# A change to a kernel

A Trainium2 kernel in Tile for eight cores. Each change is traced through the code before it is run; then its result is given, and at the end why.

## The inputs

From the reference program:

~~~python
kernel_name = 'mk_perceiver_d1_seqx_r4_3a2d67'
~~~

The reference program's inputs, by name, type and shape, before any split over the cores:

~~~text
x: bfloat16 [64, 64, 256]
ctx_1024: bfloat16 [64, 256, 256]
L0_xattn_Wq: bfloat16 [256, 256]
L0_xattn_bq: bfloat16 [256]
L0_xattn_Wk: bfloat16 [256, 256]
L0_xattn_bk: bfloat16 [256]
L0_xattn_Wv: bfloat16 [256, 256]
L0_xattn_bv: bfloat16 [256]
L0_xattn_Wo: bfloat16 [256, 256]
L0_xattn_bo: bfloat16 [256]
L0_attn_w_qkv: bfloat16 [256, 768]
L0_attn_b_qkv: bfloat16 [768]
L0_attn_w_out: bfloat16 [256, 256]
L0_attn_b_out: bfloat16 [256]
L0_ffn_w_gate: bfloat16 [1024, 256]
L0_ffn_w_up: bfloat16 [1024, 256]
L0_ffn_w_down: bfloat16 [256, 1024]
~~~

## The kernel

This version passes the check below.

~~~python
from concourse import mybir, bass
import concourse.tile as tile
from concourse.masks import make_identity
BF = mybir.dt.bfloat16
F16 = mybir.dt.float16
F32 = mybir.dt.float32
AF = mybir.ActivationFunctionType
OP = mybir.AluOpType
AX = mybir.AxisListType
PSUM = bass.MemoryType.PSUM
MAGIC = 1536.0
NEG = -1.0e38
EPS = 1e-5
CORES = [list(range(8))]
def input_shard_spec():
    a = ("core_a", "core_b", "hbm")
    return {
        "x": (a, None, None),
        "ctx_1024": (a, None, None),
        "L0_ffn_w_gate": (a, None),
        "L0_ffn_w_up": (a, None),
        "L0_ffn_w_down": (None, a),
    }
def kernel(tc, ins, outs):
    nc = tc.nc
    with (
        tc.tile_pool(name="cst", bufs=1) as cst,
        tc.tile_pool(name="big", bufs=1) as big,
        tc.tile_pool(name="wk", bufs=2) as wk,
        tc.tile_pool(name="psS", bufs=2, space=PSUM) as psS,
        tc.tile_pool(name="psA", bufs=2, space=PSUM) as psA,
        tc.tile_pool(name="psC", bufs=2, space=PSUM) as psC,
    ):
        nc.scalar.preload_act_table_set("exp_and_others")
        x_sb = cst.tile([128, 4, 256], BF, name="x_sb")
        cT = cst.tile([128, 2, 2048], BF, name="cT")
        wT = cst.tile([128, 4, 2, 256], BF, name="wT")
        wqkv = cst.tile([128, 2, 768], BF, name="wqkv")
        wout = cst.tile([128, 2, 256], BF, name="wout")
        brow = cst.tile([12, 128], BF, name="brow")
        bo_b = cst.tile([128, 2, 256], BF, name="bo_b")
        wgu = cst.tile([128, 2, 256], BF, name="wgu")
        wdn = cst.tile([128, 2, 128], BF, name="wdn")
        def rows(ap):
            return ap.rearrange("(c p) f -> p c f", p=128)
        cv = ins["ctx_1024"][:, :, :].rearrange("b t f -> (b t) f")
        xv = rows(ins["x"][:, :, :].rearrange("b t f -> (b t) f"))
        ld = nc.sync.dma_start
        def ldw(i):
            n = ["Wq", "Wk", "Wv", "Wo"][i]
            nc.sync.dma_start_transpose(out=wT[:, i], in_=ins["L0_xattn_" + n][:, :])
        def ldc(g):
            nc.sync.dma_start_transpose(out=cT[:, :, 512 * g : 512 * g + 512], in_=cv[512 * g : 512 * g + 512, :])
        lda = nc.scalar.dma_start
        lda(out=x_sb[:], in_=xv)
        for i, (n, k) in enumerate([("L0_xattn_bq", 2), ("L0_xattn_bk", 2), ("L0_xattn_bv", 2), ("L0_attn_b_qkv", 6)]):
            lda(out=brow[2 * i : 2 * i + k, :], in_=ins[n][:].rearrange("(c p) -> c p", p=128))
        ldw(1)
        ldc(0)
        ldw(0)
        ldw(2)
        ldc(1)
        ldc(2)
        ldw(3)
        ldc(3)
        lda(out=wgu[:, 0], in_=ins["L0_ffn_w_gate"][:, :])
        lda(out=wgu[:, 1], in_=ins["L0_ffn_w_up"][:, :])
        lda(out=wdn[:], in_=rows(ins["L0_ffn_w_down"][:, :]))
        for i, n in enumerate(["L0_xattn_bo", "L0_attn_b_out"]):
            ld(out=bo_b[:, i], in_=ins[n][:].unsqueeze(0).to_broadcast([128, 256]))
        ld(out=wqkv[:], in_=rows(ins["L0_attn_w_qkv"][:, :]))
        ld(out=wout[:], in_=rows(ins["L0_attn_w_out"][:, :]))
        ident = cst.tile([128, 128], BF, name="ident")
        make_identity(nc, ident[:])
        ident16 = cst.tile([128, 128], F16, name="ident16")
        nc.vector.tensor_copy(ident16[:], ident[:])
        ones = cst.tile([128, 128], F32, name="ones")
        nc.vector.memset(ones[:], 1.0)
        mask8 = cst.tile([128, 8], F32, name="mask8")
        nc.vector.tensor_reduce(mask8[:], ident[:].rearrange("p (h e) -> p h e", e=16), axis=AX.X, op=OP.add)
        mask2 = cst.tile([128, 2], F32, name="mask2")
        nc.vector.tensor_reduce(mask2[:], mask8[:].rearrange("p (j h) -> p h j", h=2), axis=AX.X, op=OP.add)
        magic = cst.tile([128, 1], F32, name="magic")
        nc.vector.memset(magic[:], MAGIC)
        mhalf = cst.tile([128, 4], F32, name="mhalf")
        nc.vector.memset(mhalf[:], -0.5)
        vaug = big.tile([128, 16, 16, 17], BF, name="vaug")
        nc.vector.memset(vaug[:, :, :, 16:17], 1.0)
        vaug2 = big.tile([128, 4, 16, 17], BF, name="vaug2")
        nc.vector.memset(vaug2[:, :, :, 16:17], 1.0)
        def ln_stats(src, n, nm):
            st = wk.tile([128, n, 6], F32, name="st" + nm)
            mv = wk.tile([128, n, 2], F32, name="mv" + nm)
            ve = wk.tile([128, n], F32, name="ve" + nm)
            rs = wk.tile([128, n], F32, name="rs" + nm)
            for i in range(n):
                nc.vector.bn_stats(st[:, i], src[:, i])
            for i in range(n):
                nc.vector.bn_aggr(mv[:, i], st[:, i])
            nc.vector.tensor_scalar(ve[:], mv[:, :, 1], EPS, None, op0=OP.add)
            nc.gpsimd.tensor_tensor(rs[:], ve[:], mhalf[:, 0:n], op=OP.pow)
            return mv, rs
        def ln_T(src, n, dst, nm, pool):
            mv, rs = ln_stats(src, n, nm)
            xn = wk.tile([128, n, 256], BF, name="xn" + nm)
            for i in range(n):
                nc.vector.tensor_scalar(
                    xn[:, i], src[:, i], mv[:, i, 0:1], rs[:, i : i + 1], op0=OP.subtract, op1=OP.mult
                )
            pt = pool.tile([128, 2, n * 128], BF, name="pt" + nm, tag="m")
            for i in range(n):
                for c in range(2):
                    nc.tensor.transpose(pt[:, c, i * 128 : i * 128 + 128], xn[:, i, c * 128 : c * 128 + 128], ident[:])
            nc.vector.tensor_copy(dst, pt[:])
        bias = cst.tile([128, 12], F32, name="bias")
        BQ, BK, BV, BQ2, BK2, BV2 = 0, 2, 4, 6, 8, 10
        xnT = big.tile([128, 2, 512], BF, name="xnT")
        qbd = big.tile([128, 2, 2, 512], BF, name="qbd")
        kT = big.tile([128, 2, 2048], BF, name="kT")
        rec_all = big.tile([128, 16, 8], F32, name="rec_all")
        xb = big.tile([128, 4, 256], F32, name="xb")
        x1 = big.tile([128, 4, 256], F32, name="x1")
        x1b = big.tile([128, 4, 256], F32, name="x1b")
        x2 = big.tile([128, 4, 256], F32, name="x2")
        mine = big.tile([128, 4, 256], BF, name="mine")
        orow = cst.tile([128, 2, 256], F32, name="orow")
        bmask = cst.tile([128, 4, 2], F32, name="bmask")
        def q_blocks(dst, P, col, eng):
            for h in range(2):
                if eng is nc.vector:
                    eng.tensor_scalar(
                        dst[:, h], P, bias[:, col : col + 1], mask2[:, h : h + 1], op0=OP.add, op1=OP.mult
                    )
                else:
                    c = col if col < 2 else col - 4
                    eng.activation(
                        dst[:, h], P, AF.Identity, bias=bmask[:, c, h : h + 1], scale=mask2[:, h : h + 1]
                    )
        def prologue():
            ln_T(x_sb, 4, xnT[:], "a", psC)
            pb = psC.tile([128, 12], BF, name="pb", tag="m")
            nc.tensor.transpose(pb[:], brow[:], ident[0:12, 0:12])
            nc.vector.tensor_copy(bias[:], pb[:])
            for i, c in enumerate((0, 6)):
                nc.vector.tensor_tensor(
                    bmask[:, 2 * i : 2 * i + 2],
                    bias[:, c : c + 2].unsqueeze(2).to_broadcast([128, 2, 2]),
                    mask2[:].unsqueeze(1).to_broadcast([128, 2, 2]),
                    op=OP.mult,
                )
        def out_bias(i):
            W, bcol = ((wT[:, 3], BV), (wout, BV2))[i]
            bv_b = cst.tile([128, 2, 128], BF, name=f"bv_b{i}")
            for hg in range(2):
                nc.vector.tensor_scalar(bv_b[:, hg], ones[:], bias[:, bcol + hg : bcol + hg + 1], None, op0=OP.mult)
            pr = psC.tile([128, 256], F32, name="pr", tag="m")
            for hg in range(2):
                nc.tensor.matmul(pr[:], bv_b[:, hg], W[:, hg], start=hg == 0, stop=hg == 1)
            nc.vector.tensor_tensor(orow[:, i], pr[:], bo_b[:, i], op=OP.add)
        def q_proj(t0, n):
            for hg in range(2):
                pq = psC.tile([128, n], F32, name="pq", tag="m")
                for ic in range(2):
                    nc.tensor.matmul(
                        pq[:], wT[:, 0, ic, hg * 128 : hg * 128 + 128], xnT[:, ic, t0 : t0 + n], start=ic == 0, stop=ic == 1
                    )
                q_blocks(qbd[:, hg, :, t0 : t0 + n], pq[:], BQ + hg, nc.vector if hg == 0 else nc.scalar)
        cneg = cst.tile([128, 8, 64], BF, name="cneg")
        def add_rows():
            nc.gpsimd.memset(cneg[:], 0.0)
            for hf in range(2):
                nc.gpsimd.affine_select(
                    out=cneg[64 * hf : 64 * hf + 64],
                    in_=cneg[64 * hf : 64 * hf + 64],
                    compare_op=OP.is_ge,
                    fill=NEG,
                    base=0,
                    pattern=[[0, 8], [1, 64]],
                    channel_multiplier=-1,
                )
            for g in range(4):
                nc.gpsimd.tensor_tensor(xb[:, g], x_sb[:, g], orow[:, 0], op=OP.add)
        def normalize(v, slot, nm):
            on = wk.tile([128, 2, 8, 16], BF, name="on" + nm)
            nc.vector.reciprocal(rec_all[:, slot : slot + 2], v[:, :, :, 16])
            nc.vector.tensor_tensor(
                on[:],
                v[:, :, :, 0:16],
                rec_all[:, slot : slot + 2].unsqueeze(3).to_broadcast([128, 2, 8, 16]),
                op=OP.mult,
            )
            return on
        def out_T(on, nm):
            pt = psC.tile([128, 2, 128], BF, name="po" + nm, tag="m")
            for b in range(2):
                nc.tensor.transpose(pt[:, b], on[:, b].rearrange("p i e -> p (i e)"), ident[:])
            oT = wk.tile([128, 2, 128], BF, name="oT" + nm)
            nc.vector.tensor_copy(
                oT[:].rearrange("p h (b q) -> p h b q", b=2), pt[:].rearrange("p b (h q) -> p h b q", h=2)
            )
            return oT
        eS = {}
        def xa(g):
            for hg in range(2):
                pk = psA.tile([128, 512], F32, name="pk", tag="m")
                for ic in range(2):
                    nc.tensor.matmul(
                        pk[:], wT[:, 1, ic, hg * 128 : hg * 128 + 128], cT[:, ic, g * 512 : g * 512 + 512], start=ic == 0, stop=ic == 1
                    )
                nc.vector.tensor_scalar(
                    kT[:, hg, g * 512 : g * 512 + 512], pk[:], bias[:, BK + hg : BK + hg + 1], None, op0=OP.add
                )
            for b in range(2):
                pv = psA.tile([128, 2, 256], F32, name="pv", tag="m")
                for kc in range(2):
                    for ic in range(2):
                        nc.tensor.matmul(
                            pv[:, kc],
                            cT[:, ic, (4 * g + 2 * b + kc) * 128 : (4 * g + 2 * b + kc) * 128 + 128],
                            wT[:, 2, ic],
                            start=ic == 0,
                            stop=ic == 1,
                        )
                c0 = 4 * g + 2 * b
                dst, src = vaug[:, c0 : c0 + 2, :, 0:16], pv[:].rearrange("p k (h e) -> p k h e", e=16)
                if b == 0:
                    nc.scalar.copy(dst, src)
                else:
                    nc.vector.tensor_copy(dst, src)
        def xs(g):
            for b in range(2):
                bb = 2 * g + b
                for jp in range(2):
                    s = psS.tile([128, 2, 2, 2, 2, 64], F32, name="s", tag="S")
                    for kc in range(2):
                        for hg in range(2):
                            for jj in range(2):
                                r = 64 * jp + 32 * jj
                                nc.tensor.matmul(
                                    s[:, jj, kc, hg],
                                    kT[r : r + 32, hg, bb * 256 + kc * 128 : bb * 256 + kc * 128 + 128],
                                    qbd[r : r + 32, hg, :, bb * 64 : bb * 64 + 64],
                                    start=True,
                                    stop=True,
                                    tile_position=(r, 0),
                                )
                    e = wk.tile([128, 2, 2, 2, 2, 64], BF, name="e", tag="e", bufs=16)
                    nc.scalar.activation(e[:], s[:], AF.Exp, scale=0.25)
                    eS[bb, jp] = e
        def xc(g):
            po = psC.tile([128, 2, 8, 17], F32, name="po", tag="m")
            for b in range(2):
                bb = 2 * g + b
                for i in range(8):
                    for hg in range(2):
                        for kc in range(2):
                            nc.tensor.matmul(
                                po[64 * hg : 64 * hg + 64, b, i],
                                eS[bb, i // 4][:, (i // 2) % 2, kc, hg, i % 2],
                                vaug[:, 2 * bb + kc, 8 * hg + i],
                                start=kc == 0,
                                stop=kc == 1,
                            )
            on = normalize(po, 2 * g, "x")
            oT = out_T(on, "x")
            pw = psC.tile([128, 256], F32, name="pw", tag="m")
            for hg in range(2):
                nc.tensor.matmul(pw[:], oT[:, hg], wT[:, 3, hg], start=hg == 0, stop=hg == 1)
            nc.vector.tensor_tensor(x1[:, g], pw[:], xb[:, g], op=OP.add)
            nc.gpsimd.tensor_tensor(x1b[:, g], x1[:, g], orow[:, 1], op=OP.add)
        st2 = {}
        def sa(hf):
            yT = wk.tile([128, 2, 256], BF, name="yT")
            ln_T(x1[:, 2 * hf : 2 * hf + 2], 2, yT[:], "b", psA)
            k2 = wk.tile([128, 2, 256], BF, name="k2")
            qb2 = wk.tile([128, 2, 2, 256], BF, name="qb2")
            def proj(dst, f):
                for ic in range(2):
                    nc.tensor.matmul(dst, wqkv[:, ic, f * 128 : f * 128 + 128], yT[:, ic], start=ic == 0, stop=ic == 1)
            for hg, eng in ((0, nc.vector), (1, nc.scalar)):
                p = psC.tile([128, 256], F32, name="pq2", tag="m")
                proj(p[:], hg)
                q_blocks(qb2[:, hg], p[:], BQ2 + hg, eng)
            for hg, eng in ((0, nc.vector), (1, nc.scalar)):
                p = psA.tile([128, 256], F32, name="pk2", tag="m")
                proj(p[:], 2 + hg)
                b_ = bias[:, BK2 + hg : BK2 + hg + 1]
                if eng is nc.vector:
                    nc.vector.tensor_scalar(k2[:, hg], p[:], b_, None, op0=OP.add)
                else:
                    nc.scalar.activation(k2[:, hg], p[:], AF.Identity, bias=b_)
            for g in range(2):
                pv = psA.tile([128, 256], F32, name="pv2", tag="m")
                for ic in range(2):
                    nc.tensor.matmul(
                        pv[:], yT[:, ic, g * 128 : g * 128 + 128], wqkv[:, ic, 512:768], start=ic == 0, stop=ic == 1
                    )
                nc.scalar.copy(vaug2[:, 2 * hf + g, :, 0:16], pv[:].rearrange("p (h e) -> p h e", e=16))
            st2[hf] = (k2, qb2)
        def ss(hf, jp):
            k2, qb2 = st2[hf]
            s = psS.tile([128, 2, 2, 2, 2, 64], F32, name="s2", tag="S")
            for jj in range(2):
                nc.tensor.matmul(
                    s[:, jj].rearrange("p g a h q -> p (g a h q)"), ident[:], cneg[:].rearrange("p h q -> p (h q)"),
                    start=True, stop=False, skip_group_check=True,
                )
            for g in range(2):
                for hg in range(2):
                    for b in range(2):
                        t0 = g * 128 + b * 64
                        for jj in range(2):
                            r = 64 * jp + 32 * jj
                            nc.tensor.matmul(
                                s[64 * b : 64 * b + 64, jj, g, hg],
                                k2[r : r + 32, hg, t0 : t0 + 64],
                                qb2[r : r + 32, hg, :, t0 : t0 + 64],
                                start=False,
                                stop=True,
                                skip_group_check=True,
                                tile_position=(r, 64 * b),
                            )
            e = wk.tile([128, 2, 2, 2, 2, 64], BF, name="e2", tag="e", bufs=16)
            nc.scalar.activation(e[:], s[:], AF.Exp, scale=0.25)
            st2[hf, jp] = e
        def sc(hf, g):
            t = 2 * hf + g
            po = psS.tile([128, 2, 512], F32, name="po2", tag="S")
            pov = po[:, :, 0:136].rearrange("p b (i e) -> p b i e", e=17)
            for i in range(8):
                for b in range(2):
                    for hg in range(2):
                        nc.tensor.matmul(
                            pov[64 * hg : 64 * hg + 64, b, i],
                            st2[hf, i // 4][64 * b : 64 * b + 64, (i // 2) % 2, g, hg, i % 2],
                            vaug2[64 * b : 64 * b + 64, t, 8 * hg + i],
                            start=True,
                            stop=True,
                        )
            on = normalize(pov, 8 + 2 * t, "s")
            oT = out_T(on, "s")
            pw = psC.tile([128, 256], F32, name="pw2", tag="m")
            for hg in range(2):
                nc.tensor.matmul(pw[:], oT[:, hg], wout[:, hg], start=hg == 0, stop=hg == 1)
            nc.vector.tensor_tensor(x2[:, t], pw[:], x1b[:, t], op=OP.add)
        wmean = cst.tile([128, 4], F32, name="wmean")
        wall = big.tile([128, 8, 6, 128], BF, name="wall")
        wv3 = [wgu[:, 0], wgu[:, 1], wdn[:].rearrange("p c f -> p (c f)")]
        wparts = cst.tile([128, 8, 4], F32, name="wparts")
        def wx1():
            wsum = cst.tile([128, 4], F32, name="wsum")
            nc.vector.memset(wsum[:], 0.0)
            for i, v in enumerate(wv3):
                junk = wk.tile([128, 256], BF, name="junk")
                nc.scalar.activation(junk[:], v, AF.Abs, accum_out=wsum[:, i : i + 1])
            psum_w = psC.tile([128, 4], F32, name="psum_w", tag="m")
            nc.tensor.matmul(psum_w[:], ones[:], wsum[:], start=True, stop=True)
            wpart = cst.tile([128, 4], F32, name="wpart")
            nc.vector.tensor_scalar(wparts[:, 0], xnT[:, 0, 0:4], 0.0, None, op0=OP.mult)
            nc.vector.tensor_copy(wpart[:], psum_w[:])
            with tc.collective(replica_groups=CORES, shared_outs=[wparts[:]], sems=1) as cc:
                (r0,) = cc.sems
                inc = cc.remote_dma_broadcast_einops(wparts[:], wpart[:], remote_sem=r0, repeat="R p c -> S p R c")
                cc.wait_inc(r0, inc, acquire=[wparts[:]])
        def wx2():
            winv = cst.tile([128, 4], F32, name="winv")
            nc.vector.tensor_reduce(wmean[:], wparts[:].rearrange("p r c -> p c r"), axis=AX.X, op=OP.add)
            nc.vector.tensor_scalar(wmean[:], wmean[:], 1.0 / 262144.0, EPS, op0=OP.mult, op1=OP.max)
            nc.vector.reciprocal(winv[:], wmean[:])
            tern = cst.tile([128, 6, 128], BF, name="tern")
            tpos = cst.tile([128, 6, 128], BF, name="tpos")
            tneg = cst.tile([128, 6, 128], BF, name="tneg")
            for i, v in enumerate(wv3):
                for t, thr, op in ((tpos, 0.5, OP.is_gt), (tneg, -0.5, OP.is_lt)):
                    nc.vector.tensor_scalar(
                        t[:, 2 * i : 2 * i + 2].rearrange("p c f -> p (c f)"),
                        v,
                        winv[:, i : i + 1],
                        thr,
                        op0=OP.mult,
                        op1=op,
                    )
            nc.vector.tensor_tensor(tern[:], tpos[:], tneg[:], op=OP.subtract)
            pt6 = psC.tile([128, 6, 128], BF, name="pt6", tag="m")
            for k in range(6):
                nc.tensor.transpose(pt6[:, k], tern[:, k], ident[:])
            wmine = cst.tile([128, 6, 128], BF, name="wmine")
            nc.vector.tensor_copy(wmine[:], pt6[:])
            with tc.collective(replica_groups=CORES, shared_outs=[wall[:]], sems=1) as cc:
                (r0,) = cc.sems
                inc = cc.remote_dma_broadcast_einops(wall[:], wmine[:], remote_sem=r0, repeat="R p k c -> S p R k c")
                cc.wait_inc(r0, inc, acquire=[wall[:]])
        fst = {}
        def fa(g):
            mx = wk.tile([128, 10], F32, name="mx", bufs=4)
            mv, rs = ln_stats(x2[:, g : g + 1], 1, "c")
            yc = wk.tile([128, 256], F32, name="yc")
            nc.vector.tensor_scalar(yc[:], x2[:, g], mv[:, 0, 0:1], None, op0=OP.subtract)
            nc.vector.tensor_reduce(mx[:, 0:1], yc[:], axis=AX.X, op=OP.max, apply_absolute_value=True)
            nc.vector.tensor_scalar(mx[:, 0:1], mx[:, 0:1], rs[:, 0:1], EPS, op0=OP.mult, op1=OP.max)
            nc.vector.reciprocal(mx[:, 1:2], mx[:, 0:1])
            nc.vector.tensor_scalar(mx[:, 1:2], mx[:, 1:2], rs[:, 0:1], 127.0, op0=OP.mult, op1=OP.mult)
            yi = wk.tile([128, 256], F16, name="yi")
            nc.vector.tensor_scalar(yi[:], yc[:], mx[:, 1:2], MAGIC, op0=OP.mult, op1=OP.add)
            nc.gpsimd.tensor_scalar(mx[:, 2:4], wmean[:, 0:2], mx[:, 0:1], 1.0 / 127.0, op0=OP.mult, op1=OP.mult)
            pt = psC.tile([128, 2, 128], F16, name="pty", tag="m")
            for c in range(2):
                nc.tensor.transpose(pt[:, c], yi[:, c * 128 : c * 128 + 128], ident16[:])
            yT = wk.tile([128, 2, 128], BF, name="yT3")
            nc.vector.tensor_scalar(yT[:], pt[:], MAGIC, 127.0, op0=OP.subtract, op1=OP.min)
            fst[g] = (mx, yT)
        def fb(g):
            mx, yT = fst[g]
            h = wk.tile([128, 1024], BF, name="h")
            for hf in range(2):
                p = psS.tile([128, 2, 512], F32, name="pgu", tag="S")
                for m in range(2):
                    for ic in range(2):
                        nc.tensor.matmul(
                            p[:, m],
                            yT[:, ic],
                            wall[:, 4 * hf : 4 * hf + 4, 2 * m + ic],
                            start=ic == 0,
                            stop=ic == 1,
                        )
                sg = wk.tile([128, 512], BF, name="sg")
                up = wk.tile([128, 512], BF, name="up")
                nc.scalar.activation(sg[:], p[:, 0], AF.Silu, scale=mx[:, 2:3])
                nc.scalar.copy(up[:], p[:, 1])
                nc.vector.tensor_tensor(h[:, hf * 512 : hf * 512 + 512], up[:], sg[:], op=OP.mult)
                nc.vector.tensor_reduce(
                    mx[:, 7 + hf : 8 + hf], h[:, hf * 512 : hf * 512 + 512], axis=AX.X, op=OP.max, apply_absolute_value=True
                )
            nc.vector.tensor_tensor(mx[:, 7:8], mx[:, 7:8], mx[:, 8:9], op=OP.max)
            nc.vector.tensor_scalar(mx[:, 4:5], mx[:, 7:8], mx[:, 3:4], EPS, op0=OP.mult, op1=OP.max)
            nc.vector.reciprocal(mx[:, 5:6], mx[:, 4:5])
            nc.vector.tensor_scalar(mx[:, 5:6], mx[:, 5:6], mx[:, 3:4], 127.0, op0=OP.mult, op1=OP.mult)
            hi = wk.tile([128, 1024], F16, name="hi")
            nc.scalar.activation(hi[:], h[:], AF.Identity, bias=magic[:], scale=mx[:, 5:6])
            nc.gpsimd.tensor_scalar(mx[:, 6:7], wmean[:, 2:3], mx[:, 4:5], 1.0 / 127.0, op0=OP.mult, op1=OP.mult)
            fst[g] = (mx, hi)
        def fc(g):
            mx, hi = fst[g]
            pth = psA.tile([128, 8, 128], F16, name="pth", tag="m")
            for c in range(8):
                nc.tensor.transpose(pth[:, c], hi[:, c * 128 : c * 128 + 128], ident16[:])
            hT = wk.tile([128, 8, 128], BF, name="hT")
            nc.vector.tensor_scalar(hT[:], pth[:], MAGIC, 127.0, op0=OP.subtract, op1=OP.min)
            py = psA.tile([128, 256], F32, name="py", tag="m")
            for c in range(8):
                nc.tensor.matmul(py[:], hT[:, c], wall[:, c, 4:6].rearrange("p k c -> p (k c)"), start=c == 0, stop=c == 7)
            nc.vector.scalar_tensor_tensor(mine[:, g], py[:], mx[:, 6:7], x2[:, g], op0=OP.mult, op1=OP.add)
        ov = outs[0][:, :, :].rearrange("b t f -> (b t) f").rearrange("(r c p) f -> c p r f", p=128, c=4)
        def send(g):
            ev = big.tile([128, 8, 256], BF, name=f"every{g}")
            with tc.collective(replica_groups=CORES, shared_outs=[ev[:]], sems=1) as cc:
                (r0,) = cc.sems
                inc = cc.remote_dma_broadcast_einops(ev[:], mine[:, g], remote_sem=r0, repeat="R p f -> S p R f")
                cc.wait_inc(r0, inc, acquire=[ev[:]])
            nc.sync.dma_start(out=ov[g], in_=ev[:])
        prologue()
        q_proj(0, 256)
        xa(0)
        xs(0)
        q_proj(256, 256)
        xa(1)
        wx1()
        out_bias(0)
        out_bias(1)
        add_rows()
        xs(1)
        xc(0)
        wx2()
        xa(2)
        xs(2)
        xc(1)
        xa(3)
        sa(0)
        xs(3)
        xc(2)
        ss(0, 0)
        ss(0, 1)
        xc(3)
        sa(1)
        sc(0, 0)
        sc(0, 1)
        ss(1, 0)
        ss(1, 1)
        fa(0)
        sc(1, 0)
        fa(1)
        sc(1, 1)
        fb(0)
        fa(2)
        fb(1)
        fa(3)
        fc(0)
        send(0)
        fb(2)
        fc(1)
        send(1)
        fb(3)
        fc(2)
        send(2)
        fc(3)
        send(3)
~~~

## The check

Each version is built for the chip and then run in the instruction-level simulator with its race detector on. The run must end, and the outputs must be finite and agree with the reference within bounds. A version can fail by a data race, a semaphore race, a deadlock, NaN or inf, wrong values, a read of memory that it has not written, or a refusal by the build. The simulator fills memory that was never written with NaN and refuses most reads of bytes that still belong to an earlier tile. Tile gives a tile its slot at its first write; tiles of one tag take their slots in the order in which the code first writes them, while other ready work may be reordered; a deadlock over slots is found when the kernel is built. The race detector takes semaphore waits and drains, with what follows from them, as order. Queue order serves between TensorE's matmuls and transposes, except in the row-tile case below; on another engine it does not order a compute instruction's write after an earlier compute instruction's read, whatever the distance. It also counts as data races, when nothing orders them, two engines on one PSUM bank and 32-partition quadrant, reads included; two matmuls from different row tiles of one tiling mode into one bank and quadrant; and two Pool instructions in which different Q7 cores both read or both write the same 16 partitions, the cores being counted from each operand's start partition. A wait on an engine's compute instruction covers its earlier compute instructions. Most reads of SBUF or PSUM bytes last written under another tensor's name are refused, padding included.

## Change 1, to the kernel above

~~~diff
--- before.py
+++ after.py
@@ -27,9 +27,9 @@
         tc.tile_pool(name="cst", bufs=1) as cst,
         tc.tile_pool(name="big", bufs=1) as big,
         tc.tile_pool(name="wk", bufs=2) as wk,
-        tc.tile_pool(name="psS", bufs=2, space=PSUM) as psS,
+        tc.tile_pool(name="psS", bufs=3, space=PSUM) as psS,
         tc.tile_pool(name="psA", bufs=2, space=PSUM) as psA,
-        tc.tile_pool(name="psC", bufs=2, space=PSUM) as psC,
+        tc.tile_pool(name="psC", bufs=3, space=PSUM) as psC,
     ):
         nc.scalar.preload_act_table_set("exp_and_others")
         x_sb = cst.tile([128, 4, 256], BF, name="x_sb")
@@ -86,8 +86,10 @@
         nc.vector.memset(mhalf[:], -0.5)
         vaug = big.tile([128, 16, 16, 17], BF, name="vaug")
         nc.vector.memset(vaug[:, :, :, 16:17], 1.0)
-        vaug2 = big.tile([128, 4, 16, 17], BF, name="vaug2")
-        nc.vector.memset(vaug2[:, :, :, 16:17], 1.0)
+        vaug2 = big.tile([128, 4, 16, 2, 17], BF, name="vaug2")
+        nc.gpsimd.memset(vaug2[:], 0.0)
+        for b in range(2):
+            nc.gpsimd.memset(vaug2[64 * b : 64 * b + 64, :, :, b, 16:17], 1.0)
         def ln_stats(src, n, nm):
             st = wk.tile([128, n, 6], F32, name="st" + nm)
             mv = wk.tile([128, n, 2], F32, name="mv" + nm)
@@ -227,26 +229,24 @@
                     nc.scalar.copy(dst, src)
                 else:
                     nc.vector.tensor_copy(dst, src)
-        def xs(g):
-            for b in range(2):
-                bb = 2 * g + b
-                for jp in range(2):
-                    s = psS.tile([128, 2, 2, 2, 2, 64], F32, name="s", tag="S")
-                    for kc in range(2):
-                        for hg in range(2):
-                            for jj in range(2):
-                                r = 64 * jp + 32 * jj
-                                nc.tensor.matmul(
-                                    s[:, jj, kc, hg],
-                                    kT[r : r + 32, hg, bb * 256 + kc * 128 : bb * 256 + kc * 128 + 128],
-                                    qbd[r : r + 32, hg, :, bb * 64 : bb * 64 + 64],
-                                    start=True,
-                                    stop=True,
-                                    tile_position=(r, 0),
-                                )
-                    e = wk.tile([128, 2, 2, 2, 2, 64], BF, name="e", tag="e", bufs=16)
-                    nc.scalar.activation(e[:], s[:], AF.Exp, scale=0.25)
-                    eS[bb, jp] = e
+        def xs(g, b):
+            bb = 2 * g + b
+            for j in range(4):
+                s = psS.tile([128, 2, 2, 2, 64], F32, name="s", tag="S")
+                r = 32 * j
+                for kc in range(2):
+                    for hg in range(2):
+                        nc.tensor.matmul(
+                            s[:, kc, hg],
+                            kT[r : r + 32, hg, bb * 256 + kc * 128 : bb * 256 + kc * 128 + 128],
+                            qbd[r : r + 32, hg, :, bb * 64 : bb * 64 + 64],
+                            start=True,
+                            stop=True,
+                            tile_position=(r, 0),
+                        )
+                e = wk.tile([128, 2, 2, 2, 64], BF, name="e", tag="e", bufs=24)
+                nc.scalar.activation(e[:], s[:], AF.Exp, scale=0.25)
+                eS[bb, j] = e
         def xc(g):
             po = psC.tile([128, 2, 8, 17], F32, name="po", tag="m")
             for b in range(2):
@@ -256,7 +256,7 @@
                         for kc in range(2):
                             nc.tensor.matmul(
                                 po[64 * hg : 64 * hg + 64, b, i],
-                                eS[bb, i // 4][:, (i // 2) % 2, kc, hg, i % 2],
+                                eS[bb, i // 2][:, kc, hg, i % 2],
                                 vaug[:, 2 * bb + kc, 8 * hg + i],
                                 start=kc == 0,
                                 stop=kc == 1,
@@ -295,49 +295,47 @@
                     nc.tensor.matmul(
                         pv[:], yT[:, ic, g * 128 : g * 128 + 128], wqkv[:, ic, 512:768], start=ic == 0, stop=ic == 1
                     )
-                nc.scalar.copy(vaug2[:, 2 * hf + g, :, 0:16], pv[:].rearrange("p (h e) -> p h e", e=16))
+                for b, eng in ((0, nc.scalar.copy), (1, nc.vector.tensor_copy)):
+                    r = slice(64 * b, 64 * b + 64)
+                    eng(vaug2[r, 2 * hf + g, :, b, 0:16], pv[r].rearrange("p (h e) -> p h e", e=16))
             st2[hf] = (k2, qb2)
-        def ss(hf, jp):
+        def ss(hf, j):
             k2, qb2 = st2[hf]
-            s = psS.tile([128, 2, 2, 2, 2, 64], F32, name="s2", tag="S")
-            for jj in range(2):
-                nc.tensor.matmul(
-                    s[:, jj].rearrange("p g a h q -> p (g a h q)"), ident[:], cneg[:].rearrange("p h q -> p (h q)"),
-                    start=True, stop=False, skip_group_check=True,
-                )
+            s = psC.tile([128, 2, 2, 2, 64], F32, name="s2", tag="m")
+            nc.tensor.matmul(
+                s[:].rearrange("p g a h q -> p (g a h q)"), ident[:], cneg[:].rearrange("p h q -> p (h q)"),
+                start=True, stop=False, skip_group_check=True,
+            )
+            r = 32 * j
             for g in range(2):
                 for hg in range(2):
                     for b in range(2):
                         t0 = g * 128 + b * 64
-                        for jj in range(2):
-                            r = 64 * jp + 32 * jj
-                            nc.tensor.matmul(
-                                s[64 * b : 64 * b + 64, jj, g, hg],
-                                k2[r : r + 32, hg, t0 : t0 + 64],
-                                qb2[r : r + 32, hg, :, t0 : t0 + 64],
-                                start=False,
-                                stop=True,
-                                skip_group_check=True,
-                                tile_position=(r, 64 * b),
-                            )
-            e = wk.tile([128, 2, 2, 2, 2, 64], BF, name="e2", tag="e", bufs=16)
+                        nc.tensor.matmul(
+                            s[64 * b : 64 * b + 64, g, hg],
+                            k2[r : r + 32, hg, t0 : t0 + 64],
+                            qb2[r : r + 32, hg, :, t0 : t0 + 64],
+                            start=False,
+                            stop=True,
+                            skip_group_check=True,
+                            tile_position=(r, 64 * b),
+                        )
+            e = wk.tile([128, 2, 2, 2, 64], BF, name="e2", tag="e2", bufs=8)
             nc.scalar.activation(e[:], s[:], AF.Exp, scale=0.25)
-            st2[hf, jp] = e
+            st2[hf, j] = e
         def sc(hf, g):
             t = 2 * hf + g
-            po = psS.tile([128, 2, 512], F32, name="po2", tag="S")
-            pov = po[:, :, 0:136].rearrange("p b (i e) -> p b i e", e=17)
+            po = psC.tile([128, 8, 2, 17], F32, name="po2", tag="m")
             for i in range(8):
-                for b in range(2):
-                    for hg in range(2):
-                        nc.tensor.matmul(
-                            pov[64 * hg : 64 * hg + 64, b, i],
-                            st2[hf, i // 4][64 * b : 64 * b + 64, (i // 2) % 2, g, hg, i % 2],
-                            vaug2[64 * b : 64 * b + 64, t, 8 * hg + i],
-                            start=True,
-                            stop=True,
-                        )
-            on = normalize(pov, 8 + 2 * t, "s")
+                for hg in range(2):
+                    nc.tensor.matmul(
+                        po[64 * hg : 64 * hg + 64, i],
+                        st2[hf, i // 2][:, g, hg, i % 2],
+                        vaug2[:, t, 8 * hg + i],
+                        start=True,
+                        stop=True,
+                    )
+            on = normalize(po[:].rearrange("p i b e -> p b i e"), 8 + 2 * t, "s")
             oT = out_T(on, "s")
             pw = psC.tile([128, 256], F32, name="pw2", tag="m")
             for hg in range(2):
@@ -413,20 +411,22 @@
             mx, yT = fst[g]
             h = wk.tile([128, 1024], BF, name="h")
             for hf in range(2):
-                p = psS.tile([128, 2, 512], F32, name="pgu", tag="S")
+                ps = []
                 for m in range(2):
+                    p = psS.tile([128, 512], F32, name="pgu", tag="S")
                     for ic in range(2):
                         nc.tensor.matmul(
-                            p[:, m],
+                            p[:],
                             yT[:, ic],
                             wall[:, 4 * hf : 4 * hf + 4, 2 * m + ic],
                             start=ic == 0,
                             stop=ic == 1,
                         )
+                    ps.append(p)
                 sg = wk.tile([128, 512], BF, name="sg")
                 up = wk.tile([128, 512], BF, name="up")
-                nc.scalar.activation(sg[:], p[:, 0], AF.Silu, scale=mx[:, 2:3])
-                nc.scalar.copy(up[:], p[:, 1])
+                nc.scalar.activation(sg[:], ps[0][:], AF.Silu, scale=mx[:, 2:3])
+                nc.scalar.copy(up[:], ps[1][:])
                 nc.vector.tensor_tensor(h[:, hf * 512 : hf * 512 + 512], up[:], sg[:], op=OP.mult)
                 nc.vector.tensor_reduce(
                     mx[:, 7 + hf : 8 + hf], h[:, hf * 512 : hf * 512 + 512], axis=AX.X, op=OP.max, apply_absolute_value=True
@@ -461,39 +461,47 @@
         prologue()
         q_proj(0, 256)
         xa(0)
-        xs(0)
+        xs(0, 0)
+        xs(0, 1)
         q_proj(256, 256)
         xa(1)
-        wx1()
+        xs(1, 0)
         out_bias(0)
         out_bias(1)
         add_rows()
-        xs(1)
         xc(0)
-        wx2()
+        wx1()
+        xs(1, 1)
         xa(2)
-        xs(2)
         xc(1)
-        xa(3)
         sa(0)
-        xs(3)
-        xc(2)
+        xs(2, 0)
+        xs(2, 1)
         ss(0, 0)
         ss(0, 1)
-        xc(3)
-        sa(1)
+        ss(0, 2)
+        ss(0, 3)
         sc(0, 0)
         sc(0, 1)
+        wx2()
+        xa(3)
+        xc(2)
+        xs(3, 0)
+        xs(3, 1)
+        xc(3)
+        fa(0)
+        sa(1)
+        fa(1)
         ss(1, 0)
         ss(1, 1)
-        fa(0)
+        ss(1, 2)
+        ss(1, 3)
         sc(1, 0)
-        fa(1)
         sc(1, 1)
+        fa(2)
+        fa(3)
         fb(0)
-        fa(2)
         fb(1)
-        fa(3)
         fc(0)
         send(0)
         fb(2)
~~~

### Trace

**Step 1. Hunks in order.**
- Pools: `psS` goes from 2 to 3 bufs, `psC` from 2 to 3.
- `vaug2` becomes `[128, 4, 16, 2, 17]`, filled by Pool memsets.
- `xs(g, b)`: four one-bank tiles with tag "S"; `e` has 24 bufs of 512 elements; key `eS[bb, j]`.
- `xc`: index `eS[bb, i // 2][:, kc, hg, i % 2]`.
- `sa`: `pv2` is evacuated half by ScalarE, half by VectorE.
- `ss(hf, j)`: one-bank tile in `psC`; new tag "e2", 8 bufs.
- `sc`: `po2` in `psC`, one K=128 matmul per (i, hg).
- `fb`: two one-bank tiles instead of one two-bank tile.
- Call order: `wx1` and `wx2` later, `xs` split, all four `fa` before `fb(0)`.

**Step 2. PSUM space.** `s` is 2·2·2·64·4 = 2048 B, one bank. `pgu` is 512·4 = 2048 B, one bank. So psS takes 3 banks. The largest psA tiles, `pk`, `pv` and `pth`, are 2048 B each: 2 banks. In psC, `pta` is 2·512·2 = 2048 B, `s2` 2048 B, `po2` 8·2·17·4 = 1088 B and `pt6` 1536 B: 3 banks. The sum is 8 of 8.

**Step 3. SBUF.** The old `e` was 16·2048 = 32 KiB. The new ones are 24·1024 + 8·1024 = 32 KiB. `vaug2` grows by 2176 B. The growth is small, so no sum is formed.

**Step 4. Pool memsets on `vaug2`.** `nc.gpsimd.memset(vaug2[:], 0.0)` starts at partition 0, so partitions 64–79 belong to core 4. At b=1 the second memset starts at partition 64, so its core 0 writes 64–79. Can the two writes race? The Trainium skill's GPSIMD page says consecutive Pool instructions are no barrier between Q7 cores and asks for a semaphore wait. Both writes go through the tile `vaug2` with overlapping access patterns, a WAW dependency in the access history from which Tile generates its semaphores. No `tile_critical` encloses them. An ordered wait is therefore expected, though the emitted wait itself is not visible. The b=0 and b=1 memsets touch disjoint partitions.

**Step 5. `xs` indices.** For j=0, r=0; j=2, r=64; j=3, r=96. Rows 32j..32j+31 hold heads 2j and 2j+1, and `mask2` separates them in `qbd`'s h axis. `s[:, kc, hg]` is [128, 2, 64], matching the moving [32, 2, 64]. `xc` at i=0 takes j=0, h=0; i=5 takes j=2, h=1; i=7 takes j=3, h=1. These are the right heads.
Do two row tiles meet in one bank? Each tile uses a single r. The next user of the slot comes after `nc.scalar.activation(e[:], s[:], ...)` releases it.

**Step 6. `ss`.** The identity matmul, `start=True`, writes all 512 columns on 128 partitions and sets their bits. Then, with one r, b=0 writes partitions 0–63 and b=1 64–127 at `tile_position=(r, 64 * b)`, `start=False`, adding to the mask. Only one row tile of the 32-row mode enters the bank; the identity matmul uses the full array, a different mode, and earlier TensorE queue order precedes it. No other `start=True` enters this bank while it is live.

**Step 7. `sc` algebra.** In block (g, hg, h), partition half b of `e2` holds batch b's keys against batch b's queries. Contraction over 128 rows with `vaug2[:, t, 8*hg+i]`, [128, 2, 17], gives, for column group b, only rows of half b if the other half is zero. The full memset puts zero there, `sa` writes `vaug2[r, 2*hf+g, :, b, 0:16]` only on the matching half, and the ones column is likewise matching. `e2` is finite: masked scores go to exp of a hugely negative number. So 0·finite adds nothing.
The output [64, 2, 17] at `po[64*hg:..., i]` has 34 columns. Every matmul has `start=True`; clearing bits leaves the data, and no later matmul accumulates there. `normalize` receives "p b i e", giving `[:, :, :, 16]` as [128, 2, 8], which fits `rec_all[:, 8+2t : 10+2t]`; at t=3 that is 14:16 of 16.

**Step 8. `sa` evacuation.** ScalarE reads `pv[0:64]`, VectorE `pv[64:128]`: one bank, different quadrants. That is permitted by the PSUM page of the Trainium skill, and Tile additionally serializes same-bank pairs. Input and output start at the same partition, 0 or 64, and shapes [64, 16, 16] agree. `eng(dst, src)` is positional, as in the earlier calls.

**Step 9. `e` slots.** Writes: xs(0) 8, xs(1,0) 12, xc(0) frees 8, xs(1,1), xc(1), xs(2) reaching 24 issued, xs(3) reuses the first eight, whose readers are in the earlier `xc(0)`. `e2`: four for hf=0 and four for hf=1, 8 slots. No shortage.

**Step 10. Four `fa` before `fb(0)`.** `mx` has bufs=4, enough. `yT3` keeps the pool's 2. `fa(0)` and `fa(1)` take both slots, and their readers are the matmuls in `fb(0)` and `fb(1)`. `fa(2)` writes a third `yT3` before `fb(0)` in code order. Is this a cycle? The write waits for the slot of `fa(0)`. What does `fb(0)` need? Its `yT` and `mx` from `fa(0)`, `wall`, tag "S" slots (last users `xs(3,1)`, done), and `h`, `sg`, `up`, `hi`, for which it is first. None comes from `fa(2)` or `fa(3)`.
Meanwhile `pty` of `fa(2)` and `fa(3)` hold two of three psC slots, and nothing after them writes tag "m" of psC: `fb` uses psS, `fc` psA. Tiles of one tag keep first-write order, and other ready work may go ahead, so `fb(0)` is scheduled past the blocked write, frees a slot, and `fb(1)` frees the next for `fa(3)`. No cycle.

**Step 11. `fb` slots.** hf=0 takes p0 and p1; hf=1 takes p2, then p0's slot after the Silu, which needs only p0 and `mx[:, 2:3]`. This proceeds.

**Step 12. Moved calls.** `xc(0)` follows xs(0,·) and `add_rows`; `xc(1)` follows xs(1,1). `sa(0)` follows xc(0) and xc(1); `sa(1)` follows xc(3). `xs(2,·)` uses tokens 256–383, from `q_proj(256, 256)`. `wx1` precedes `wx2`; `wx2` precedes `fa(0)`, which reads `wmean`, and `fb(0)`, which reads `wall`. Collectives keep their own semaphores and order on every core.

**Step 13. Weighing.** No wrong index, unwritten byte or over-full memory was found. The possible faults are step 10 as a slot deadlock, if the scheduler could not pass the blocked `yT3` write, and step 4 as a Pool race, if the WAW got no wait. The riskiest new access is the `fa(2)` write of `yT3`, closed by `fb(0)`'s matmuls on `yT[:, ic]` needing nothing behind it. The forecast is a pass.

Verdict before the run: it passes the check (chance of passing: 77 in 100).

### Result

The version passed the check.

## Why change 1 passed

A near version read memory that it had not written, or went out of bounds:

~~~text
concourse.bass_interp.WorkerFailure: Worker process crashed during simulation: 1 (exit code 1), 2 (exit code 1), 3 (exit code 1), 4 (exit code 1), 5 (exit code 1), 6 (exit code 1), 7 (exit code 1), 8 (exit code 1)
Worker 1 raised RuntimeError: Attempt to read data for sbuf tensor xb_170 (id: 29) accessed memory that's uninitialized
(The other workers' errors are in this exception's `raised`, and on stderr.)
~~~

From that version to this one:

~~~diff
--- before.py
+++ after.py
@@ -467,10 +467,10 @@
         xa(1)
         xs(1, 0)
+        out_bias(0)
+        out_bias(1)
+        add_rows()
         xc(0)
         wx1()
         xs(1, 1)
-        out_bias(0)
-        out_bias(1)
-        add_rows()
         xa(2)
         xc(1)
~~~

One place to break is the new call order, because `xc` reads, among others, two buffers that other helpers fill. It reads them in `nc.vector.tensor_tensor(x1[:, g], pw[:], xb[:, g], op=OP.add)` and `nc.gpsimd.tensor_tensor(x1b[:, g], x1[:, g], orow[:, 1], op=OP.add)`. The only writer of `xb` is `add_rows()`, and the only writer of `orow` is `out_bias(i)`.

Tile builds its dependencies from the accesses already traced. A read traced after the write waits for it. A read traced before the write gets no edge to it, and the later write is merely held behind the read. Here `out_bias(0)`, `out_bias(1)` and `add_rows()` stand before `xc(0)`, so both reads have a writer traced before them.

The near version has those three calls after `xs(1, 1)`, with `xc(0)` already traced. Its message, "sbuf tensor xb_170 ... accessed memory that's uninitialized", names exactly that buffer. Only the `x1` add reads `xb`, and only its g = 0 copy is traced before `add_rows()` there. `orow[:, 1]` would have been unwritten there too, but the message does not reach it.

The message shows the unwritten read. The link to call order comes from the code and from how Tile traces accesses. The unchanged kernel also calls all three before `xc(0)`.

On a chip. No chip run of this version is shown, and a pass in the simulator leaves that open.

The trace in hindsight. The forecast was right. Step 12 decided it with "`xc(0)` follows xs(0,·) and `add_rows`", though it quoted neither the read of `xb` nor `out_bias` as writer of `orow`, and step 13 ranked the third `yT3` write as the riskiest access instead.

The recount holds: 8 banks, 32 KiB for both `e` tags, 2176 B of growth, and 24 `e` tiles before `xs(3, 0)` reuses slots.

The pass settles, for build and simulator, step 4's doubt over the Pool memsets and step 10's over the slots. Both had rested on unseen builder behaviour: the emitted wait, and the scheduler passing a blocked write.

To carry over. When a change reorders calls to helpers that share buffers in a Tile kernel, list what each moved helper reads and find the call that writes it earlier in the code, since Tile gives a read no edge to a write traced after it.
